# A change to a kernel

A Trainium2 kernel in raw Bass. Each change is traced through the code before it is run; then its result is given, and at the end why.

## The inputs

From the reference program:

~~~python
kernel_name = 'mk_gnn_resnorm_d1_gnn_r8_6ab0a4'
_drawn_inputs = setup_inputs
def setup_inputs(seed: int=0):
    np.random.seed(seed)
    _w = jnp.asarray
    def _rec_inputs():
        import jax
        import jax.numpy as jnp
        _gk = jax.random.key(seed)
        x = -0.0005121 + 1.001 * jax.random.normal(jax.random.fold_in(_gk, 1), (6250, 64), jnp.float32)
        src = jax.random.randint(jax.random.fold_in(_gk, 2), (200000,), 0, 6250, jnp.int32)
        dst = jax.random.randint(jax.random.fold_in(_gk, 3), (200000,), 0, 6250, jnp.int32)
        _o = jnp.argsort(dst, stable=True)
        src = src[_o]
        dst = dst[_o]
        return (x, src, dst)
    x, src, dst = _rec_inputs()
    def _L0_gnn_setup():
        import jax, jax.numpy as jnp
        import numpy as np
        N_NODES = 6250
        N_EDGES = 100000
        IN_CH = 64
        HID = 128
        OUT_CH = 64
        BN_EPS = 1e-05
        key = jax.random.key(seed)
        k = jax.random.split(key, 6)
        x = jax.random.normal(k[0], (N_NODES, IN_CH), dtype=jnp.float32)
        edge_index = jax.random.randint(k[1], (2, N_EDGES), 0, N_NODES, dtype=jnp.int64)
        gamma = jnp.ones((IN_CH,), dtype=jnp.float32)
        beta = jnp.zeros((IN_CH,), dtype=jnp.float32)
        W1 = jax.random.normal(k[2], (2 * IN_CH, HID), dtype=jnp.float32) * 0.05
        b1 = jnp.zeros((HID,), dtype=jnp.float32)
        W2 = jax.random.normal(k[3], (HID, OUT_CH), dtype=jnp.float32) * 0.05
        b2 = jnp.zeros((OUT_CH,), dtype=jnp.float32)
        return {'x': x, 'edge_index': edge_index, 'gamma': gamma, 'beta': beta, 'W1': W1, 'b1': b1, 'W2': W2, 'b2': b2}
    _L0_gnn_all = _L0_gnn_setup()
    _L0_gnn_in = {k: v for k, v in _L0_gnn_all.items() if k in ('gamma', 'beta', 'W1', 'b1', 'W2', 'b2')}
    del _L0_gnn_all
    return {'x': x, 'src': src, 'dst': dst, 'L0_gnn_gamma': _L0_gnn_in['gamma'], 'L0_gnn_beta': _L0_gnn_in['beta'], 'L0_gnn_W1': _L0_gnn_in['W1'], 'L0_gnn_b1': _L0_gnn_in['b1'], 'L0_gnn_W2': _L0_gnn_in['W2'], 'L0_gnn_b2': _L0_gnn_in['b2']}
def setup_inputs(seed=0):
    import zlib
    import numpy as np
    out = dict(_drawn_inputs(seed))
    spreads = {'L0_gnn_gamma': (1.0, 0.2),
     'L0_gnn_beta': (0.0, 0.504),
     'L0_gnn_b1': (0.0, 0.1),
     'L0_gnn_b2': (0.0, 0.1)}
    factors = {}
    for name, (base, spread) in spreads.items():
        noise = np.random.default_rng([zlib.crc32(name.encode()), seed]).standard_normal(out[name].shape)
        drawn = base * np.exp(spread * noise) if base else spread * noise
        out[name] = jnp.asarray(drawn.astype(out[name].dtype))
    for name, factor in factors.items():
        out[name] = (out[name] * factor).astype(out[name].dtype)
    return out
~~~

## The kernel

This version passes the check below. Parts that the changes do not touch are left out, as marked.

~~~python
import concourse.bass as bass
import concourse.mybir as mybir
import numpy as np
from contextlib import ExitStack
def edge_conv_program(nc, x, src, dst, gamma, beta, W1, b1, W2, b2, out):
    f32, i32, bf16 = mybir.dt.float32, mybir.dt.int32, mybir.dt.bfloat16
    ALU, ACT, AX = mybir.AluOpType, mybir.ActivationFunctionType, mybir.AxisListType
    P = 128
    N, C = x.shape
    E = src.shape[0]
    HID = W1.shape[1]
    C1 = C + 1
    TG = 4
    GE = TG * P
    WI = 2
    WE = WI * GE
    SL = 42
    NPC = 3
    SR = SL * NPC
    WB = 7
    NI = -(-E // (2 * WE)) * WI
    NW = -(-(NI // WI) // WB) * WB
    NI = NW * WI
    S = NW * WE
    BASE = (0, E - S)
    TILES = S // P
    SB = 112
# ... lines 28 to 33 stand in the diff
    REST = 8
    NX = 12
    NS = 4
    LB = NW - WB
    GROUPS = [(w, w + WB) for w in range(0, LB, WB)] + [(LB, NW - 2), (NW - 2, NW)]
    ROWS = 64 + SL
    SCALE = -(2.0 ** 112)
    EPS = 1e-5
# ... lines 42 to 48 stand in the diff
    for k in range(NI):
        if tiles == (len(picked) + 1) * TN:
            picked.append(k + 1)
        want = total * max(k - 1, 0) // (NI - REST) - tiles
        want = max(0, min(want, 8, (len(picked) + 1) * TN - tiles, total - tiles))
# ... lines 54 to 71 left out
    a_dram = nc.dram_tensor("a_dram", [N + SL, NPC, HID], bf16, kind="Internal").ap()
    xp_dram = nc.dram_tensor("xp_dram", [N + SL, C], f32, kind="Internal").ap()
    ctx = ExitStack()
    with ctx:
        def sb(name, shape, dt=f32):
            return ctx.enter_context(nc.sbuf_tensor(name, shape, dt))
        def pb(name, shape, dt=f32):
            return ctx.enter_context(nc.psum_tensor(name, shape, dt))
        def sem(name):
            return ctx.enter_context(nc.semaphore(name))
        ident = sb("ident", [P, P])
        ones = sb("ones", [P, P])
        eps_col = sb("eps_col", [P, 1])
# ... lines 85 to 88 left out
        slot_rep = sb("slot_rep", [1, SR])
        slot_key = sb("slot_key", [P, 1])
# ... lines 91 to 94 left out
        dst_r = sb("dst_r", [NW, 2, WE + 2], i32)
        win_key = sb("win_key", [NW, 2])
        win_pick = sb("win_pick", [NW, 2])
# ... lines 98 to 101 left out
        first_a = sb("first_a", [1, 2, NW + 1], i32)
        first_o = sb("first_o", [1, 2, NW + 1], i32)
        first_f = sb("first_f", [1, 2, NW + 1])
# ... lines 105 to 109 left out
        tail_far = sb("tail_far", [P, WB])
        xtab = sb("xtab", [P, NPC, TN, C], bf16)
# ... lines 112 to 120 stand in the diff
        bias1 = sb("bias1", [HID, 1])
        b2b = sb("b2b", [P, C])
        gam = sb("gam", [P, 1])
        bet = sb("bet", [P, 1])
        bn = sb("bn", [P, 6])
        oh = sb("oh", [P, NOH, 2 * GE], bf16)
        node0 = sb("node0", [P, 1])
        minus_key = sb("minus_key", [P, 1])
        xs = sb("xs", [P, NX, TG, 2, C])
        kb = sb("kb", [P, NS, 2 * WE], bf16)
        rb = sb("rb", [P, NS, WE], bf16)
        aw = sb("aw", [SR, NS, 2, HID], bf16)
        hid = sb("hid", [HID, 2, 2, GE])
# ... lines 134 to 139 left out
        best = sb("best", [P, 1 + N])
# ... lines 141 to 149 left out
        yblk = sb("yblk", [P, C])
# ... lines 151 to 172 stand in the diff
        ps_acc = pb("ps_acc", [P, GE])
        ps_g = pb("ps_g", [P, GE])
        ps_r = pb("ps_r", [P, GE])
        ps_k = pb("ps_k", [P, GE])
        acc_v = ps_acc[0:ROWS, 0:WB * C1].rearrange("p (w c) -> p w c", c=C1)
# ... lines 178 to 203 stand in the diff
        order_ready, order_ps, flag_ready = sem("order_ready"), sem("order_ps"), sem("flag_ready")
# ... lines 205 to 211 stand in the diff
        key_in = [sem(f"key_in{s}") for s in range(NS)]
        rst_in = [sem(f"rst_in{s}") for s in range(NS)]
        aw_in = [sem(f"aw_in{s}") for s in range(NS)]
        xwin_in = sem("xwin_in")
        src_b_in, node_key_ready, node_ps = sem("src_b_in"), sem("node_key_ready"), sem("node_ps")
        oh_ready, segment_ps = sem("oh_ready"), sem("segment_ps")
# ... lines 218 to 223 left out
        end_step, end_sq, end_std, xwin_used = sem("end_step"), sem("end_sq"), sem("end_std"), sem("xwin_used")
        y_ready, y_out, tail_out = sem("y_ready"), sem("y_out"), sem("tail_out")
        g_in, g_pair_in, g_x_ps, g_x_sb = sem("g_in"), sem("g_pair_in"), sem("g_x_ps"), sem("g_x_sb")
        g_hid_ps, g_hid_sb, g_msg_ps, g_msg = sem("g_hid_ps"), sem("g_hid_sb"), sem("g_msg_ps"), sem("g_msg")
        g_col, g_merged, g_block, g_acc_ps, g_acc_sb = sem("g_col"), sem("g_merged"), sem("g_block"), sem("g_acc_ps"), sem("g_acc_sb")
        g_step, g_sq, g_std, g_x_in, g_y, g_out = sem("g_step"), sem("g_sq"), sem("g_std"), sem("g_x_in"), sem("g_y"), sem("g_out")
# ... lines 230 to 235 stand in the diff
            if N % P:
                body(N // P, N - P)
        def edge_tiles(eng, body):
            with eng.Fori(0, E // P) as i:
                body(i, i * P)
            if E % P:
                body(E // P, E - P)
        @block.sync
        def _(sp):
# ... lines 245 to 253 stand in the diff
            sp.dma_start(dst_r[97:NW, 0, :], overlapped(dst, 97 * WE - 1, NW - 97, WE + 2, WE)).then_inc(dst_in, 16)
            sp.dma_start(dst_r[0:96, 1, :], overlapped(dst, E - S - 1, 96, WE + 2, WE)).then_inc(dst_in, 16)
            sp.dma_start(dst_r[96:NW - 1, 1, :], overlapped(dst, E - S + 96 * WE - 1, NW - 97, WE + 2, WE)).then_inc(dst_in, 16)
            sp.dma_start(dst_r[NW - 1:NW, 1, 0:WE + 1], overlapped(dst, E - WE - 1, 1, WE + 1, WE)).then_inc(dst_in, 16)
            for h in range(2):
                tiles = src[BASE[h]:BASE[h] + S].rearrange("(b q e) -> q b e", q=SB, e=P)
                sp.dma_start(src_tv[0:SB, h, 1:NB, :], tiles[:, 1:NB, :]).then_inc(src_in, 16)
            def load_src(m):
                if m > 0:
                    sp.wait_ge(node_key_ready, m)
                for h in range(2):
                    e0 = BASE[h] + picked[m] * GE
# ... lines 266 to 271 left out
            sp.wait_ge(reset_ready, 1)
            sp.dma_start(reset_dram, reset[:, :, :].rearrange("w h e -> w (h e)")).then_inc(keys_out, 16)
# ... lines 274 to 285 stand in the diff
            sp.dma_start(xp_dram[xw:N, :], x[xw:N, :]).then_inc(xp_out, 16)
            sp.wait_ge(flag_ready, 1)
            windowed = sp.value_load(in_order[0:1, 0:1], min_val=0, max_val=1)
            def starts(ap, last):
# ... lines 290 to 309 left out
            def store_nodes(b):
                sp.wait_ge(y_ready, b + 1)
                for w in range(b * WB, (b + 1) * WB):
                    if w > 0:
                        sp.wait_ge(y_out, 32 * w)
                    firsts = starts(first_o[0:1, :, w], N - SL)
# ... lines 316 to 326 stand in the diff
                sp.wait_ge(xp_out, 48)
                load_nodes(0)
                segment = 2
                for w in range(NW):
# ... lines 331 to 340 left out
                sp.wait_ge(tail_out, 16 * WB)
# ... lines 342 to 349 stand in the diff
                    sp.wait_ge(g_y, b + 1)
                    sp.dma_start(out[bass.ds(first, P), :], yblk[:, :]).then_inc(g_out, 16)
                node_blocks(sp, node_block)
                sp.wait_ge(g_out, 16 + 16 * -(-N // P))
# ... lines 354 to 408 left out
        def _(act):
            act.wait_ge(pads_ready, 3)
            act.dma_start(first_a[:, 0, :], bass.AP(tensor=dst.tensor, offset=0, ap=[[0, 1], [WE, NW + 1], [1, 1]]),
                          allow_slow_non_contiguous=True).then_inc(win_in, 16)
            act.dma_start(first_a[:, 1, 0:NW], bass.AP(tensor=dst.tensor, offset=E - S, ap=[[0, 1], [WE, NW], [1, 1]]),
                          allow_slow_non_contiguous=True).then_inc(win_in, 16)
            for h in range(2):
# ... lines 416 to 463 stand in the diff
                    act.wait_ge(node_ps, m)
# ... lines 465 to 471 stand in the diff
            windowed = act.value_load(in_order[0:1, 0:1], min_val=0, max_val=1)
            with act.If(windowed == 1):
                def window_onehot(k):
                    w, i = divmod(k, WI)
                    s = w % NS
# ... lines 477 to 502 left out
                for k in range(NI + 2):
# ... lines 504 to 517 left out
                    if k < NI:
# ... lines 519 to 521 left out
                        for h in range(2):
# ... lines 523 to 528 stand in the diff
                        node_keys(segment)
# ... lines 530 to 557 left out
        def _(dve):
            done = [0]
            def chain(ins):
                done[0] += 1
                ins.then_inc(dve_step, 1)
                dve.wait_ge(dve_step, done[0])
# ... lines 564 to 577 left out
            dve.memset(runmax[:, 1, GE - 1:GE], SCALE).then_inc(ones_ready, 1)
            dve.memset(xwin[:, :, :], 0.0).then_inc(zeros_ready, 1)
            dve.memset(xs[:, 0, :, 1, :], 0.0).then_inc(zeros_ready, 1)
            dve.sem_inc(g_merged, 1)
            dve.wait_ge(consts_ready, 5)
# ... lines 583 to 655 stand in the diff
            chain(dve.tensor_scalar(order[:, 0:1], dst_r[0:1, 1, GE:GE + 1], -1.0, -1.0, ALU.mult, ALU.add))
            chain(dve.tensor_tensor(order[:, 2:3], order[:, 0:1], first_f[:, 0, NW:NW + 1], ALU.add))
# ... lines 658 to 667 stand in the diff
            dve.tensor_scalar(in_order[:, :], order[:, 6:7], 0.0, None, ALU.is_ge).then_inc(flag_ready, 1)
            chain(dve.memset(ps_acc[:, 0:GE - SL], 0.0))
            chain(dve.tensor_copy(slots_ps, slot_row[:, :]))
            dve.wait_ge(tail_ps, 1)
# ... lines 672 to 681 stand in the diff
                def take_nodes(m):
                    dve.wait_ge(node_key_ready, m + 1)
                    if m > 0:
                        dve.wait_ge(oh_ready, m * TN)
                    dve.tensor_copy(ps_k[0:PN, :], node_key.bitcast(f32)).then_inc(node_ps, 1)
                    dve.wait_ge(node_ps, m + 1)
                def x_rest_piece(g):
                    t0, t1 = g * TG, min(TN, g * TG + TG)
                    dve.wait_ge(x_hi, g + 1)
                    dve.tensor_tensor(xn[0:PN, t0:t1, :], xn[0:PN, t0:t1, :], xtab[0:PN, 0, t0:t1, :], ALU.subtract).then_inc(x_rest, 1)
                def x_lo_piece(g):
                    t0, t1 = g * TG, min(TN, g * TG + TG)
# ... lines 694 to 739 left out
                for k in range(NI + 2):
# ... lines 741 to 763 left out
                    if j >= 0:
                        if j + 1 < NI:
# ... lines 766 to 771 stand in the diff
                                          ALU.is_equal).then_inc(pick_ready, 1)
# ... lines 773 to 822 left out
        def _(pe):
            pe.wait_ge(consts_ready, 2)
            pe.wait_ge(src_f_ready, 1)
# ... lines 826 to 843 stand in the diff
                    for h in range(2):
# ... lines 845 to 891 stand in the diff
            windowed = pe.value_load(in_order[0:1, 0:1], min_val=0, max_val=1)
            with pe.If(windowed == 1):
                def select(n):
                    t = n % TN
                    if n < TN and t % TG == 0:
                        pe.wait_ge(x_lo, t // TG + 1)
                    pe.wait_ge(oh_ready, n + 1)
                    for w in range(NPC):
                        for h in range(2):
                            last = pe.matmul(ps_g[h * C:(h + 1) * C, :], xtab[0:PN, w, t, :], oh[0:PN, n % NOH, h * GE:(h + 1) * GE],
# ... lines 902 to 907 stand in the diff
                    for _ in range(fill[k][place] if k < NI else 0):
                        select(n)
                        n += 1
                def rows_across(k):
                    g = gathered.index(k)
                    pe.wait_ge(rows_in[g % NX], landed(g))
                    for t in range(TG):
                        last = pe.transpose(ps_x[:, t * P:(t + 1) * P], xs[:, g % NX, t, :, :].rearrange("p h c -> p (h c)"), ident[:, :])
# ... lines 916 to 918 left out
                for k in range(NI + 2):
                    select_some(k, 0)
                    j = k - 1
                    if 0 <= j < NI:
# ... lines 923 to 925 left out
                        for h in range(2):
                            last = pe.matmul(ps_m[h * C:(h + 1) * C, :], w2[:, :], hid[:, j % 2, h, :], start=True, stop=True)
                        last.then_inc(msg_ps, 1)
                    select_some(k, 1)
# ... lines 930 to 935 stand in the diff
                    if k < NI:
# ... lines 937 to 955 left out
                    if j >= 0:
# ... lines 957 to 963 left out
                        for t in range(TG):
                            for h in range(2):
                                last = pe.matmul(ps_acc[h * 64:h * 64 + SL, p * C1:(p + 1) * C1], pick[:, j % 2, t * 2 + h, :],
                                                 rows[:, j % 2, t * 2 + h, :], start=(i == 0 and t == 0),
                                                 stop=(i == WI - 1 and t == TG - 1))
# ... lines 969 to 974 stand in the diff
                    pe.wait_ge(consts_ready, 4)
                    pe.wait_ge(g_pair_in, gathered)
                    for side in range(2):
                        last = pe.transpose(ps_x[0:C, side * P:(side + 1) * P], pair[:, side, :], ident[:, :])
# ... lines 979 to 985 stand in the diff
                def node_block(b, first):
                    pe.wait_ge(g_acc_sb, b + 1)
                    pe.wait_ge(g_block, b + 1)
                    pe.transpose(ps_acc[:, 0:C1], msg[:, :], ident[0:C1, 0:C1]).then_inc(g_acc_ps, 1)
# ... lines 990 to 1004 left out
~~~

## The check

Each version is built for the chip and then run in the instruction-level simulator with its race detector on. The run must end, and the outputs must be finite and agree with the reference within bounds. A version can fail by a data race, a semaphore race, a deadlock, NaN or inf, wrong values, a read of memory that it has not written, or a refusal by the build. The simulator fills memory that was never written with NaN and refuses most reads of bytes that still belong to an earlier tile.

## Change 1, to the kernel above

~~~diff
--- before.py
+++ after.py
@@ -28,6 +28,9 @@
     NB = TILES // SB
     PN, TN = 125, N // 125
     XG = -(-TN // TG)
+    TH = TN // 2
+    AG = -(-TH // TG)
+    AU = 2 * AG
     NOH = 14
     AHEAD = 5
     PICKED = 26
@@ -42,7 +45,7 @@
     FAR = 1.0e6
     GT = -(-E // P)
     ND = 8
-    assert C == 64 and HID == P and S <= E < 2 * S and TILES == NB * SB and N == PN * TN and NW <= P
+    assert C == 64 and HID == P and S <= E < 2 * S and TILES == NB * SB and N == PN * TN and TN == 2 * TH and NW <= P
     assert E - S >= 1 and 2 * S - E >= GE and SB % TG == 0
     total = PICKED * TN
     picked, fill, tiles, taken_at = [], [], 0, []
@@ -112,9 +115,9 @@
         late = sb("late", [P, TN * C])
         part = sb("part", [P, C])
         part_sq = sb("part_sq", [P, C])
-        w_a = sb("w_a", [C, HID])
+        w_a = sb("w_a", [P, HID])
         w_b = sb("w_b", [P, HID])
-        w_ab = sb("w_ab", [C, HID])
+        w_ab = sb("w_ab", [P, HID])
         w_xs = sb("w_xs", [P, HID])
         w2 = sb("w2", [HID, C])
         b1c = sb("b1c", [HID, 1])
@@ -151,22 +154,25 @@
         src_tv = src_t[:, :].rearrange("p (h b e) -> p h b e", h=2, b=NB)
         src_b = src_t[0:PN, 0:2 * GE]
         xn = late[:, :].rearrange("p (t c) -> p t c", c=C)
+        xn_v = late[:, :].rearrange("p (q a) -> p q a", q=TH)
         xf = late[0:C, 0:2 * P]
         node_key = best[0:PN, 0:GE].bitcast(bf16)
         xg = best[:, GE:3 * GE].rearrange("p (u e) -> p u e", u=2)
         onehot = best[0:SR, 3 * GE:5 * GE].bitcast(bf16).rearrange("p (u h e) -> p u h e", u=2, h=2)
         pick = best[:, 5 * GE:5 * GE + 2 * TG * 2 * SL].rearrange("p (u n s) -> p u n s", u=2, s=SL)
-        a_st = oh[:, :, :].rearrange("p n e -> p (n e)")[:, 0:NS * TG * NPC * HID]\
-            .rearrange("p (s t w c) -> p s t w c", s=NS, t=TG, w=NPC)
+        a_st = oh[:, :, :].rearrange("p n e -> p (n e)")[:, 0:4 * TG * NPC * HID]\
+            .rearrange("p (s t h w c) -> p s t h w c", s=2, t=TG, h=2, w=NPC)
         keys, reset = oh[0:NW, NOH - 4:NOH - 2, :], oh[0:NW, NOH - 2:NOH, :]
         step = step_t[0:NW, :, :]
         sums = step_t[:, :, :].rearrange("p h e -> p (h e)")[0:ROWS, 0:WB * C].rearrange("p (w c) -> p w c", c=C)
         res, cen = part[:, :], part_sq[:, :]
-        xt = best[0:C, 0:N]
-        xc = kb[:, :, :].rearrange("p s e -> p (s e)").bitcast(f32)[0:PN, 0:TN * C].rearrange("p (t c) -> p t c", c=C)
+        xt = best[:, 0:TH * PN]
+        fold = best[:, TH * PN:TH * PN + P]
+        stat = best[:, TH * PN + P:TH * PN + P + 16]
+        squares = kb[:, :, :].rearrange("p s e -> p (s e)").bitcast(f32)[:, 0:TH * PN]
         src_f = rb[:, :, :].rearrange("p s e -> p (s e)").bitcast(f32)[0:SB, 0:2 * NB * P]\
             .rearrange("p (h b e) -> p h b e", h=2, b=NB)
-        last_r = hid[0:NW, :, :, :].rearrange("p a h e -> p a (h e)")
+        last_r = best[0:NW, 8 * GE:8 * GE + 2 * WE].rearrange("p (h e) -> p h e", h=2)
         ps_x = pb("ps_x", [P, GE])
         ps_h = pb("ps_h", [HID, 2, GE])
         ps_m = pb("ps_m", [P, GE])
@@ -178,26 +184,29 @@
         slots_ps = ps_acc[:, GE - SL:GE]
         slots_v = slots_ps.rearrange("p (a n) -> p a n", a=1).to_broadcast([P, TG * 2, SL])
         ps_xt = [ps_x, ps_k]
-        ps_a = [ps_x, ps_m, ps_k]
+        ps_a = [ps_x, ps_m, ps_k, ps_r]
         ps_order = ps_acc[0:1, 0:1]
         node_keys_ps = ps_k[0:PN, :].bitcast(bf16)
-        ps_sum = ps_g[:, 0:C]
-        ps_var = ps_g[:, 0:2]
-        ps_bias = ps_g[:, 0:1]
+        ps_sum = ps_g[:, 0:1]
+        ps_var = ps_g[:, 1:2]
+        ps_bias = ps_g[:, 2:3]
         ps_slot = ps_m[0:SR, 0:1]
         ps_tail = ps_m[0:ROWS, 0:WB + 1]
         ps_src = [ps_h[:, 0, :], ps_h[:, 1, :]]
+        X_PARTS = [(0, 3 * TG), (3 * TG, TH)]
         SRC_GROUPS = [(1, 3), (3, 5), (5, NB)]
         LAST_GROUPS = [(i, h) for i in range(WI) for h in range(2)]
         consts_ready, ones_ready, zeros_ready = sem("consts_ready"), sem("ones_ready"), sem("zeros_ready")
         cols_ready = sem("cols_ready")
         x_hi, x_rest, x_mid, x_lo = sem("x_hi"), sem("x_rest"), sem("x_mid"), sem("x_lo")
-        src_first, src_in, dst_in, x_in = sem("src_first"), sem("src_in"), sem("dst_in"), sem("x_in")
+        src_first, src_in, dst_in = sem("src_first"), sem("src_in"), sem("dst_in")
+        x_in = [sem(f"x_in{n}") for n in range(2)]
+        fold_sum_ready, warm = sem("fold_sum_ready"), sem("warm")
         win_in, par_in = sem("win_in"), sem("par_in")
         pads_ready = sem("pads_ready")
         src_f_ready, src_ps, src_ix_ready = sem("src_f_ready"), sem("src_ps"), sem("src_ix_ready")
         xt_ps, xt_sb = sem("xt_ps"), sem("xt_sb")
-        part_ready, sum_ps, xc_ready, sq_ready, var_ps = sem("part_ready"), sem("sum_ps"), sem("xc_ready"), sem("sq_ready"), sem("var_ps")
+        part_ready, sum_ps, mean_ready, sq_ready, var_ps = sem("part_ready"), sem("sum_ps"), sem("mean_ready"), sem("sq_ready"), sem("var_ps")
         std_in, std_ready, fold_ready, bias_ps, weights_ready = sem("std_in"), sem("std_ready"), sem("fold_ready"), sem("bias_ps"), sem("weights_ready")
         keys_ready, reset_ready, step_ready = sem("keys_ready"), sem("reset_ready"), sem("step_ready")
         last_r_ready, last_ps, last_ready = sem("last_r_ready"), sem("last_ps"), sem("last_ready")
@@ -205,7 +214,7 @@
         slot_ps, slot_key_ready = sem("slot_ps"), sem("slot_key_ready")
         firsts_ready, tail_ps, tail_ready = sem("firsts_ready"), sem("tail_ps"), sem("tail_ready")
         a_ps, a_hi, a_rest, a_mid, a_lo = sem("a_ps"), sem("a_hi"), sem("a_rest"), sem("a_mid"), sem("a_lo")
-        a_out = [sem(f"a_out{s}") for s in range(NS)]
+        a_out = [sem(f"a_out{s}") for s in range(2)]
         keys_out, xp_out = sem("keys_out"), sem("xp_out")
         dve_step = sem("dve_step")
         rows_in = [sem(f"rows_in{u}") for u in range(NX)]
@@ -230,6 +239,8 @@
         block = ctx.enter_context(nc.Block())
         def overlapped(ap, start, rows_, width, stride):
             return bass.AP(tensor=ap.tensor, offset=start, ap=[[stride, rows_], [1, width]])
+        def unit_tiles(u):
+            return min(TG, TH - u // 2 * TG)
         def node_blocks(eng, body):
             with eng.Fori(0, N // P) as b:
                 body(b, b * P)
@@ -245,9 +256,10 @@
             for h in range(2):
                 tiles = src[BASE[h]:BASE[h] + S].rearrange("(b q e) -> q b e", q=SB, e=P)
                 sp.dma_start(src_tv[0:SB, h, 0, :], tiles[:, 0, :]).then_inc(src_first, 16)
-            nodes = x.rearrange("(p t) c -> p t c", t=TN)
-            sp.dma_start(xn[0:112, :, :], nodes[0:112, :, :]).then_inc(x_in, 16)
-            sp.dma_start(xn[112:PN, :, :], nodes[112:PN, :, :]).then_inc(x_in, 16)
+            nodes = x.rearrange("(p q h) c -> p q (h c)", h=2, q=TH)
+            for n, (q0, q1) in enumerate(X_PARTS):
+                for p0, p1 in ((0, 112), (112, PN)):
+                    sp.dma_start(xn_v[p0:p1, q0:q1, :], nodes[p0:p1, q0:q1, :]).then_inc(x_in[n], 16)
             sp.wait_ge(pads_ready, 2)
             sp.dma_start(dst_r[0:1, 0, 1:WE + 2], overlapped(dst, 0, 1, WE + 1, WE)).then_inc(dst_in, 16)
             sp.dma_start(dst_r[1:97, 0, :], overlapped(dst, WE - 1, 96, WE + 2, WE)).then_inc(dst_in, 16)
@@ -274,12 +286,13 @@
             sp.wait_ge(zeros_ready, 2)
             sp.dma_start(a_dram[N:N + SL, :, :].rearrange("n w c -> n (w c)"), zeros[0:SL, :]).then_inc(keys_out, 16)
             sp.dma_start(xp_dram[N:N + SL, :], zeros_f[0:SL, :]).then_inc(xp_out, 16)
-            table = a_dram[0:N, :, :].rearrange("(p t) w c -> p t w c", t=TN)
-            for g in range(XG):
-                t0, t1 = g * TG, min(TN, g * TG + TG)
-                sp.wait_ge(a_lo, g + 1)
+            table = a_dram[0:N, :, :].rearrange("(p q h) w c -> p q (h w c)", h=2, q=TH)
+            for g in range(AG):
+                q0, q1 = g * TG, min(TH, g * TG + TG)
+                sp.wait_ge(a_lo, 2 * g + 2)
                 for p0, p1 in ((0, 112), (112, PN)):
-                    sp.dma_start(table[p0:p1, t0:t1, :, :], a_st[p0:p1, g % NS, 0:t1 - t0, :, :]).then_inc(a_out[g % NS], 16)
+                    sp.dma_start(table[p0:p1, q0:q1, :], a_st[p0:p1, g % 2, 0:q1 - q0, :, :, :].rearrange("p t h w c -> p t (h w c)"))\
+                        .then_inc(a_out[g % 2], 16)
             xw = 96 * (N // 96)
             sp.dma_start(xp_dram[0:xw, :].rearrange("(p t) c -> p (t c)", p=96),
                          x[0:xw, :].rearrange("(p t) c -> p (t c)", p=96)).then_inc(xp_out, 16)
@@ -316,11 +329,11 @@
                     for h in range(2):
                         sp.dma_start(out[bass.ds(firsts[h], SL), :], y[h * 64:h * 64 + SL, w % WB, :]).then_inc(y_out, 16)
             with sp.If(windowed == 1):
-                sp.wait_ge(weights_ready, 1)
+                sp.wait_ge(weights_ready, 2)
                 sp.wait_ge(src_ix_ready, 5)
                 sp.wait_ge(keys_out, 48)
-                for s in range(NS):
-                    sp.wait_ge(a_out[s], 32 * len(range(s, XG, NS)))
+                for s in range(2):
+                    sp.wait_ge(a_out[s], 32 * len(range(s, AG, 2)))
                 for w in range(NS):
                     load_window(w)
                 load_src(1)
@@ -342,8 +355,8 @@
             with sp.Else():
                 sp.wait_ge(keys_out, 48)
                 sp.wait_ge(xp_out, 48)
-                for s in range(NS):
-                    sp.wait_ge(a_out[s], 32 * len(range(s, XG, NS)))
+                for s in range(2):
+                    sp.wait_ge(a_out[s], 32 * len(range(s, AG, 2)))
                 def node_block(b, first):
                     sp.wait_ge(g_step, b * 6 + 2)
                     sp.dma_start(xblk[:, :], x[bass.ds(first, P), :]).then_inc(g_x_in, 16)
@@ -416,48 +429,55 @@
                 act.dma_start(w_b[h * C:(h + 1) * C, :], W1[C:2 * C, :]).then_inc(par_in, 16)
                 act.dma_start(gam[h * C:(h + 1) * C, :], gamma.rearrange("(c a) -> c a", a=1)).then_inc(par_in, 16)
                 act.dma_start(bet[h * C:(h + 1) * C, :], beta.rearrange("(c a) -> c a", a=1)).then_inc(par_in, 16)
-            act.dma_start(w_a[:, :], W1[0:C, :]).then_inc(par_in, 16)
+                act.dma_start(w_a[h * C:(h + 1) * C, :], W1[0:C, :]).then_inc(par_in, 16)
             act.dma_start(w2[:, :], W2).then_inc(par_in, 16)
             act.dma_start(b1c[:, :], b1.rearrange("(c a) -> c a", a=1)).then_inc(par_in, 16)
             act.dma_start(b2b[:, :], b2.rearrange("(a c) -> a c", a=1).to_broadcast([P, C])).then_inc(par_in, 16)
             act.sem_inc(g_out, 16)
             act.sem_inc(g_acc_sb, 1)
             act.sem_inc(g_step, 6)
-            for g in range(XG):
-                t0, t1 = g * TG, min(TN, g * TG + TG)
+            act.wait_ge(ones_ready, 3)
+            act.activation(bn[:, 2:3], eps_col[:, :], ACT.Sqrt).then_inc(warm, 1)
+            for g in range(AG):
+                q0, q1 = g * TG, min(TH, g * TG + TG)
                 act.wait_ge(xt_ps, g + 1)
-                act.activation(xt[:, t0 * PN:t1 * PN], ps_xt[g % 2][0:C, 0:(t1 - t0) * PN], ACT.Copy).then_inc(xt_sb, 1)
-            act.wait_ge(xc_ready, 1)
-            act.activation(xc, xc, ACT.Square).then_inc(sq_ready, 1)
-            for g in range(XG):
+                act.activation(xt[:, q0 * PN:q1 * PN], ps_xt[g % 2][:, 0:(q1 - q0) * PN], ACT.Copy, accum_out=stat[:, g:g + 1])\
+                    .then_inc(xt_sb, 1)
+            act.wait_ge(mean_ready, 1)
+            act.activation(squares, xt, ACT.Square, bias=stat[:, AG + 1:AG + 2], accum_out=stat[:, AG + 2:AG + 3]).then_inc(sq_ready, 1)
+            def x_hi_piece(g):
                 t0, t1 = g * TG, min(TN, g * TG + TG)
                 act.activation(xtab[0:PN, 0, t0:t1, :], xn[0:PN, t0:t1, :], ACT.Copy).then_inc(x_hi, 1)
+            for g in range(4):
+                x_hi_piece(g)
+            act.wait_ge(warm, 1)
             act.wait_ge(std_in, 1)
             act.activation(bn[:, 2:3], bn[:, 1:2], ACT.Sqrt).then_inc(std_ready, 1)
-            def split_hi(g):
-                t0, t1 = g * TG, min(TN, g * TG + TG)
-                act.wait_ge(a_ps, g + 1)
-                if g >= NS:
-                    act.wait_ge(a_out[g % NS], 32 * (g // NS))
-                act.activation(a_st[0:PN, g % NS, 0:t1 - t0, 0, :],
-                               ps_a[g % 3][0:PN, 0:(t1 - t0) * HID].rearrange("p (t c) -> p t c", c=HID), ACT.Copy).then_inc(a_hi, 1)
-            def split_mid(g):
-                t0, t1 = g * TG, min(TN, g * TG + TG)
-                act.wait_ge(a_rest, g + 1)
-                act.activation(a_st[0:PN, g % NS, 0:t1 - t0, 1, :],
-                               ps_a[g % 3][0:PN, 0:(t1 - t0) * HID].rearrange("p (t c) -> p t c", c=HID), ACT.Copy).then_inc(a_mid, 1)
-            split_hi(0)
-            for g in range(XG):
-                if g + 1 < XG:
-                    split_hi(g + 1)
-                split_mid(g)
+            def split_hi(u):
+                n = unit_tiles(u)
+                act.wait_ge(a_ps, u // 2 + 1)
+                if u >= 4 and u % 2 == 0:
+                    act.wait_ge(a_out[u // 2 % 2], 32 * (u // 4))
+                act.activation(a_st[0:PN, u // 2 % 2, 0:n, u % 2, 0, :],
+                               ps_a[u % 4][0:PN, 0:n * HID].rearrange("p (t c) -> p t c", c=HID), ACT.Copy).then_inc(a_hi, 1)
+            def split_mid(u):
+                n = unit_tiles(u)
+                act.wait_ge(a_rest, u + 1)
+                act.activation(a_st[0:PN, u // 2 % 2, 0:n, u % 2, 1, :],
+                               ps_a[u % 4][0:PN, 0:n * HID].rearrange("p (t c) -> p t c", c=HID), ACT.Copy).then_inc(a_mid, 1)
             act.wait_ge(step_ready, 1)
             act.activation(down[:, :, :], step[:, :, :], ACT.Relu, scale=-1.0, accum_out=order_col[:, :]).then_inc(order_ready, 1)
+            split_hi(0)
+            for u in range(AU):
+                if u + 1 < AU:
+                    split_hi(u + 1)
+                split_mid(u)
+            for g in range(4, XG):
+                x_hi_piece(g)
             last_v = last_key[:, :, :, :].rearrange("p (w i) t h -> p t w i h", i=WI)
-            for n, (i, h) in enumerate(LAST_GROUPS):
+            def last_piece(n, i, h):
                 act.wait_ge(last_ps, n + 1)
-                act.activation(last_v[:, :, :, i, h], ps_src[n % 2][:, 0:TG * NW].rearrange("p (t w) -> p t w", w=NW),
-                               ACT.Copy).then_inc(last_ready, 1)
+                act.activation(last_v[:, :, :, i, h], ps_r[:, 0:TG * NW].rearrange("p (t w) -> p t w", w=NW), ACT.Copy).then_inc(last_ready, 1)
             def node_keys(m):
                 act.wait_ge(src_b_in, 32 * m + 32)
                 if m > 0:
@@ -465,7 +485,7 @@
                 act.activation(node_key, src_b, ACT.Identity, bias=node0[0:PN, :]).then_inc(node_key_ready, 1)
             act.wait_ge(cols_ready, 1)
             node_keys(0)
-            act.wait_ge(weights_ready, 1)
+            act.wait_ge(weights_ready, 2)
             act.wait_ge(ones_ready, 3)
             act.wait_ge(cols_ready, 2)
             act.wait_ge(flag_ready, 1)
@@ -523,6 +543,8 @@
                             act.activation(hid[:, k % 2, h, :], ps_h[:, h, :], ACT.Relu, bias=bias1[:, :]).then_inc(hid_sb, 1)
                     if k + 1 < NI:
                         window_onehot(k + 1)
+                    for n in range(2 * k, min(2 * k + 2, len(LAST_GROUPS))):
+                        last_piece(n, *LAST_GROUPS[n])
                     for g in range(2 * k, min(2 * k + 2, XG)):
                         x_mid_piece(g)
                     if segment < PICKED and k == first_step[segment - 1] + 1:
@@ -583,73 +605,66 @@
             dve.tensor_scalar(node0[:, :], part_col[:, :], -float(TN), 0.5, ALU.mult, ALU.add).then_inc(cols_ready, 1)
             chain(dve.tensor_scalar(upper[:, :], part_col[:, :], 64.0, -64.0, ALU.is_ge, ALU.mult))
             chain(dve.tensor_tensor(slot0[:, :], part_col[:, :], upper[:, :], ALU.add))
-            dve.wait_ge(x_in, 32)
-            dve.tensor_reduce(part[0:PN, :], xn[0:PN, :, :].rearrange("p t c -> p c t"), AX.X, ALU.add).then_inc(part_ready, 1)
-            dve.wait_ge(src_in, 32)
-            dve.tensor_copy(src_f[:, :, 1:NB, :], src_tv[0:SB, :, 1:NB, :]).then_inc(src_f_ready, 1)
+            for h in range(2):
+                dve.tensor_tensor(fold[:, h * C:(h + 1) * C], ident[:, 0:C], ident[:, C:P], ALU.add).then_inc(fold_sum_ready, 1)
+            dve.wait_ge(xt_sb, AG)
+            dve.tensor_reduce(stat[:, AG:AG + 1], stat[:, 0:AG], AX.X, ALU.add).then_inc(part_ready, 1)
             dve.wait_ge(sum_ps, 1)
-            dve.scalar_tensor_tensor(xc, ps_sum[0:PN, :].rearrange("p (a c) -> p a c", a=1).to_broadcast([PN, TN, C]), -1.0 / N,
-                                     xn[0:PN, :, :], ALU.mult, ALU.add).then_inc(xc_ready, 1)
+            dve.tensor_scalar(stat[:, AG + 1:AG + 2], ps_sum, -1.0 / N, None, ALU.mult).then_inc(mean_ready, 1)
+            dve.wait_ge(mean_ready, 1)
+            chain(dve.tensor_scalar(bn[:, 0:1], stat[:, AG + 1:AG + 2], -1.0, None, ALU.mult))
+            dve.wait_ge(slot_ps, 1)
+            dve.tensor_copy(slot_key[0:SR, :], ps_slot).then_inc(slot_key_ready, 1)
+            dve.wait_ge(slot_key_ready, 1)
+            dve.tensor_scalar(minus_key[0:SR, :], slot_key[0:SR, :], -1.0, None, ALU.mult).then_inc(cols_ready, 1)
+            dve.wait_ge(par_in, 176)
+            chain(dve.tensor_tensor(w_ab[:, :], w_a[:, :], w_b[:, :], ALU.subtract))
             dve.wait_ge(dst_in, 96)
             chain(dve.tensor_scalar(win_key[:, :], dst_r[:, :, 1:2].rearrange("w h a -> w (h a)"), -1.0, None, ALU.add))
             chain(dve.memset(win_key[0:1, 0:1], -1.0))
             for h in range(2):
                 dve.tensor_scalar(keys[:, h, :], dst_r[:, h, 1:WE + 1], win_key[:, h:h + 1], None, ALU.subtract).then_inc(keys_ready, 1)
             dve.tensor_tensor(step[:, :, :], dst_r[:, :, 1:WE + 2], dst_r[:, :, 0:WE + 1], ALU.subtract).then_inc(step_ready, 1)
-            dve.wait_ge(sq_ready, 1)
-            dve.tensor_reduce(part_sq[0:PN, :], xc.rearrange("p t c -> p c t"), AX.X, ALU.add).then_inc(part_ready, 1)
-            dve.wait_ge(step_ready, 1)
-            dve.tensor_scalar(reset[:, :, :], step[:, :, 0:WE], SCALE, None, ALU.mult).then_inc(reset_ready, 1)
+            dve.wait_ge(var_ps, 1)
+            dve.tensor_scalar(bn[:, 1:2], ps_var, 1.0 / N, EPS, ALU.mult, ALU.add).then_inc(std_in, 1)
+            dve.wait_ge(std_ready, 1)
+            chain(dve.reciprocal(bn[:, 3:4], bn[:, 2:3]))
+            chain(dve.tensor_tensor(bn[:, 4:5], bn[:, 3:4], gam[:, :], ALU.mult))
+            dve.tensor_scalar(w_ab[:, :], w_ab[:, :], bn[:, 4:5], None, ALU.mult).then_inc(fold_ready, 1)
+            chain(dve.tensor_tensor(bn[:, 3:4], bn[:, 0:1], bn[:, 4:5], ALU.mult))
+            dve.tensor_tensor(bn[:, 5:6], bet[:, :], bn[:, 3:4], ALU.subtract).then_inc(fold_ready, 1)
+            dve.tensor_scalar(w_xs[:, :], w_b[:, :], bn[:, 4:5], None, ALU.mult).then_inc(weights_ready, 1)
+            def split_rest(u):
+                n = unit_tiles(u)
+                bank = ps_a[u % 4][0:PN, 0:n * HID].rearrange("p (t c) -> p t c", c=HID)
+                dve.wait_ge(a_hi, u + 1)
+                dve.tensor_tensor(bank, bank, a_st[0:PN, u // 2 % 2, 0:n, u % 2, 0, :], ALU.subtract).then_inc(a_rest, 1)
+            def split_lo(u):
+                n = unit_tiles(u)
+                bank = ps_a[u % 4][0:PN, 0:n * HID].rearrange("p (t c) -> p t c", c=HID)
+                dve.wait_ge(a_mid, u + 1)
+                dve.tensor_tensor(a_st[0:PN, u // 2 % 2, 0:n, u % 2, 2, :], bank, a_st[0:PN, u // 2 % 2, 0:n, u % 2, 1, :],
+                                  ALU.subtract).then_inc(a_lo, 1)
             def take_src(n):
                 b0, b1 = SRC_GROUPS[n]
                 dve.wait_ge(src_ps, n + 2)
                 dve.tensor_copy(src_ix[:, b0:b1, :, :],
                                 ps_src[(n + 1) % 2][:, 0:(b1 - b0) * 2 * SB].rearrange("p (b h q) -> p b q h", h=2, q=SB))\
                     .then_inc(src_ix_ready, 1)
-            take_src(0)
-            take_src(1)
-            dve.wait_ge(var_ps, 1)
-            dve.tensor_scalar(bn[:, 1:2], ps_var[:, 0:1], 1.0 / N, EPS, ALU.mult, ALU.add).then_inc(std_in, 1)
-            chain(dve.tensor_scalar(bn[:, 0:1], ps_var[:, 1:2], 1.0 / N, None, ALU.mult))
-            dve.wait_ge(std_ready, 1)
-            dve.wait_ge(par_in, 160)
-            chain(dve.reciprocal(bn[:, 3:4], bn[:, 2:3]))
-            chain(dve.tensor_tensor(bn[:, 4:5], bn[:, 3:4], gam[:, :], ALU.mult))
-            chain(dve.tensor_tensor(bn[:, 3:4], bn[:, 0:1], bn[:, 4:5], ALU.mult))
-            chain(dve.tensor_tensor(bn[:, 5:6], bet[:, :], bn[:, 3:4], ALU.subtract))
-            chain(dve.tensor_tensor(w_ab[:, :], w_a[:, :], w_b[0:C, :], ALU.subtract))
-            chain(dve.tensor_scalar(w_ab[:, :], w_ab[:, :], bn[0:C, 4:5], None, ALU.mult))
-            dve.tensor_scalar(w_xs[:, :], w_b[:, :], bn[:, 4:5], None, ALU.mult).then_inc(fold_ready, 1)
-            def split_rest(g):
-                n = (min(TN, g * TG + TG) - g * TG) * HID
-                bank = ps_a[g % 3][0:PN, 0:n].rearrange("p (t c) -> p t c", c=HID)
-                dve.wait_ge(a_hi, g + 1)
-                dve.tensor_tensor(bank, bank, a_st[0:PN, g % NS, 0:n // HID, 0, :], ALU.subtract).then_inc(a_rest, 1)
-            def split_lo(g):
-                n = (min(TN, g * TG + TG) - g * TG) * HID
-                bank = ps_a[g % 3][0:PN, 0:n].rearrange("p (t c) -> p t c", c=HID)
-                dve.wait_ge(a_mid, g + 1)
-                dve.tensor_tensor(a_st[0:PN, g % NS, 0:n // HID, 2, :], bank, a_st[0:PN, g % NS, 0:n // HID, 1, :],
-                                  ALU.subtract).then_inc(a_lo, 1)
-            dve.wait_ge(xt_ps, XG)
+            dve.wait_ge(step_ready, 1)
+            dve.tensor_scalar(reset[:, :, :], step[:, :, 0:WE], SCALE, None, ALU.mult).then_inc(reset_ready, 1)
             split_rest(0)
-            for g in range(XG):
-                if g + 1 < XG:
-                    split_rest(g + 1)
-                split_lo(g)
-            take_src(2)
+            for u in range(AU):
+                if u + 1 < AU:
+                    split_rest(u + 1)
+                if u == 0:
+                    dve.wait_ge(src_in, 32)
+                    dve.tensor_copy(src_f[:, :, 1:NB, :], src_tv[0:SB, :, 1:NB, :]).then_inc(src_f_ready, 1)
+                split_lo(u)
+                if u in (3, 5, 7):
+                    take_src((u - 3) // 2)
             dve.wait_ge(bias_ps, 1)
             dve.tensor_tensor(bias1[:, :], ps_bias, b1c[:, :], ALU.add).then_inc(weights_ready, 1)
-            dve.wait_ge(win_in, 32)
-            chain(dve.memset(first_a[:, 0, 0:1], 0))
-            chain(dve.tensor_copy(first_f[:, :, :], first_a[:, :, :]))
-            chain(dve.tensor_copy(first_o[:, :, :], first_a[:, :, :]))
-            chain(dve.tensor_copy(first_o[:, 1, 0:1], first_a[:, 0, NW:NW + 1]))
-            chain(dve.tensor_copy(win_pick[:, :], win_key[:, :]))
-            chain(dve.tensor_scalar(win_pick[0:1, 1:2], first_f[:, 0, NW:NW + 1], -1.0, None, ALU.add))
-            for h in range(2):
-                chain(dve.tensor_scalar(last_r[:, h, :], dst_r[:, h, 1:WE + 1], win_pick[:, h:h + 1], None, ALU.subtract))
-                dve.scalar_tensor_tensor(last_r[:, h, :], step[:, h, 1:WE + 1], 0.0, last_r[:, h, :], ALU.is_gt, ALU.mult).then_inc(last_r_ready, 1)
             chain(dve.tensor_tensor(span[:, :, :], first_f[:, :, 1:NW + 1], first_f[:, :, 0:NW], ALU.subtract))
             chain(dve.tensor_reduce(order[:, 0:1], span[:, :, :].rearrange("a h w -> a (h w)"), AX.X, ALU.max))
             chain(dve.tensor_scalar(order[:, 1:2], order[:, 0:1], -1.0, float(SL - 1), ALU.mult, ALU.add))
@@ -658,10 +673,6 @@
             chain(dve.tensor_scalar(order[:, 0:1], first_f[:, 0, LB - 1:LB], -1.0, -float(SL), ALU.mult, ALU.add))
             chain(dve.tensor_tensor(order[:, 3:4], order[:, 0:1], first_f[:, 0, NW:NW + 1], ALU.add))
             chain(dve.tensor_scalar(order[:, 4:5], first_f[:, 1, LB - 1:LB], -1.0, float(N - SL), ALU.mult, ALU.add))
-            dve.wait_ge(slot_ps, 1)
-            dve.tensor_copy(slot_key[0:SR, :], ps_slot).then_inc(slot_key_ready, 1)
-            dve.wait_ge(slot_key_ready, 1)
-            dve.tensor_scalar(minus_key[0:SR, :], slot_key[0:SR, :], -1.0, None, ALU.mult).then_inc(cols_ready, 1)
             dve.wait_ge(order_ps, 1)
             chain(dve.tensor_scalar(order[:, 5:6], ps_order, -1.0, None, ALU.mult))
             chain(dve.tensor_reduce(order[:, 6:7], order[:, 1:6], AX.X, ALU.min))
@@ -672,10 +683,15 @@
             chain(dve.tensor_scalar(tail_f[0:ROWS, :], ps_tail[:, 0:WB], slot0[0:ROWS, :], None, ALU.add))
             chain(dve.tensor_tensor(tail_far[0:ROWS, :], tail_f[0:ROWS, :], ps_tail[:, 1:WB + 1], ALU.is_ge))
             dve.scalar_tensor_tensor(tail_ix[0:ROWS, :], tail_far[0:ROWS, :], FAR, tail_f[0:ROWS, :], ALU.mult, ALU.add).then_inc(tail_ready, 1)
-            dve.wait_ge(last_ready, len(LAST_GROUPS))
+            chain(dve.tensor_copy(win_pick[:, :], win_key[:, :]))
+            chain(dve.tensor_scalar(win_pick[0:1, 1:2], first_f[:, 0, NW:NW + 1], -1.0, None, ALU.add))
+            dve.wait_ge(a_ps, AG)
+            for h in range(2):
+                chain(dve.tensor_scalar(last_r[:, h, :], dst_r[:, h, 1:WE + 1], win_pick[:, h:h + 1], None, ALU.subtract))
+                dve.scalar_tensor_tensor(last_r[:, h, :], step[:, h, 1:WE + 1], 0.0, last_r[:, h, :], ALU.is_gt, ALU.mult).then_inc(last_r_ready, 1)
             dve.wait_ge(keys_out, 48)
-            for s in range(NS):
-                dve.wait_ge(a_out[s], 32 * len(range(s, XG, NS)))
+            for s in range(2):
+                dve.wait_ge(a_out[s], 32 * len(range(s, AG, 2)))
             dve.wait_ge(flag_ready, 1)
             windowed = dve.value_load(in_order[0:1, 0:1], min_val=0, max_val=1)
             with dve.If(windowed == 1):
@@ -766,6 +782,8 @@
                             dve.wait_ge(msg_ps, j + 2)
                         else:
                             dve.wait_ge(turn_ps, j + 1)
+                        if j == 0:
+                            dve.wait_ge(last_ready, len(LAST_GROUPS))
                         dve.tensor_tensor(pick[:, j % 2, :, :], slots_v,
                                           last_key[:, j, :, :].rearrange("p t h -> p (t h)")
                                           .rearrange("p (n a) -> p n a", a=1).to_broadcast([P, TG * 2, SL]),
@@ -826,18 +844,23 @@
             for h in range(2):
                 last = pe.transpose(ps_src[0][:, h * SB:(h + 1) * SB], src_f[:, h, 0, :], ident[0:SB, 0:SB])
             last.then_inc(src_ps, 1)
-            pe.wait_ge(x_in, 32)
-            for g in range(XG):
-                t0, t1 = g * TG, min(TN, g * TG + TG)
+            for g in range(AG):
+                q0, q1 = g * TG, min(TH, g * TG + TG)
+                for n in range(2):
+                    if q0 == X_PARTS[n][0]:
+                        pe.wait_ge(x_in[n], 32)
                 if g >= 2:
                     pe.wait_ge(xt_sb, g - 1)
-                for t in range(t0, t1):
-                    last = pe.transpose(ps_xt[g % 2][0:C, (t - t0) * PN:(t - t0 + 1) * PN], xn[0:PN, t, :], ident[0:PN, 0:PN])
+                for q in range(q0, q1):
+                    last = pe.transpose(ps_xt[g % 2][:, (q - q0) * PN:(q - q0 + 1) * PN], xn_v[0:PN, q, :], ident[0:PN, 0:PN])
                 last.then_inc(xt_ps, 1)
-                if g == 3:
-                    pe.wait_ge(ones_ready, 1)
-                    pe.wait_ge(part_ready, 1)
-                    pe.matmul(ps_sum, ones[0:PN, :], part[0:PN, :], start=True, stop=True).then_inc(sum_ps, 1)
+            pe.wait_ge(fold_sum_ready, 2)
+            pe.wait_ge(part_ready, 1)
+            pe.matmul(ps_sum, fold, stat[:, AG:AG + 1], start=True, stop=True).then_inc(sum_ps, 1)
+            pe.wait_ge(consts_ready, 4)
+            pe.matmul(ps_slot, slot_rep[:, :], ones[0:1, 0:1], start=True, stop=True).then_inc(slot_ps, 1)
+            pe.wait_ge(sq_ready, 1)
+            pe.matmul(ps_var, fold, stat[:, AG + 2:AG + 3], start=True, stop=True).then_inc(var_ps, 1)
             def transpose_src(n):
                 b0, b1 = SRC_GROUPS[n]
                 for b in range(b0, b1):
@@ -845,47 +868,38 @@
                         c0 = ((b - b0) * 2 + h) * SB
                         last = pe.transpose(ps_src[(n + 1) % 2][:, c0:c0 + SB], src_f[:, h, b, :], ident[0:SB, 0:SB])
                 last.then_inc(src_ps, 1)
-            pe.wait_ge(src_f_ready, 2)
-            transpose_src(0)
-            pe.wait_ge(src_ix_ready, 2)
-            transpose_src(1)
-            pe.wait_ge(part_ready, 2)
-            for col, of in ((0, part_sq), (1, part)):
-                for h in range(2):
-                    last = pe.matmul(ps_var[h * C:(h + 1) * C, col:col + 1], of[0:PN, :], ones[0:PN, 0:1], start=True, stop=True)
-            last.then_inc(var_ps, 1)
-            pe.wait_ge(src_ix_ready, 3)
-            transpose_src(2)
+            def table_tiles(g):
+                q0, q1 = g * TG, min(TH, g * TG + TG)
+                if g >= 2:
+                    pe.wait_ge(a_lo, 2 * g - 2)
+                for q in range(q0, q1):
+                    for h in range(2):
+                        last = pe.matmul(ps_a[(2 * g + h) % 4][0:PN, (q - q0) * HID:(q - q0 + 1) * HID],
+                                         xt[h * C:(h + 1) * C, q * PN:(q + 1) * PN], w_ab[h * C:(h + 1) * C, :], start=True, stop=True)
+                last.then_inc(a_ps, 1)
+            pe.wait_ge(slot_key_ready, 1)
             pe.wait_ge(fold_ready, 1)
-            pe.matmul(ps_bias, w_a[:, :], bn[0:C, 5:6], start=True, stop=True).then_inc(bias_ps, 1)
-            pe.wait_ge(xt_sb, XG)
-            for g in range(XG):
-                t0, t1 = g * TG, min(TN, g * TG + TG)
-                if g >= 3:
-                    pe.wait_ge(a_lo, g - 2)
-                for t in range(t0, t1):
-                    last = pe.matmul(ps_a[g % 3][0:PN, (t - t0) * HID:(t - t0 + 1) * HID], xt[:, t * PN:(t + 1) * PN], w_ab[:, :],
-                                     start=True, stop=True)
-                last.then_inc(a_ps, 1)
-            pe.wait_ge(a_lo, XG)
-            pe.wait_ge(consts_ready, 4)
-            pe.matmul(ps_slot, slot_rep[:, :], ones[0:1, 0:1], start=True, stop=True).then_inc(slot_ps, 1)
-            pe.wait_ge(src_ix_ready, 5)
-            for n, (i, h) in enumerate(LAST_GROUPS):
-                pe.wait_ge(last_r_ready, h + 1)
-                if n >= 2:
-                    pe.wait_ge(last_ready, n - 1)
-                for t in range(TG):
-                    e0 = (i * TG + t) * P
-                    last = pe.transpose(ps_src[n % 2][:, t * NW:(t + 1) * NW], last_r[:, h, e0:e0 + P], ident[0:NW, 0:NW])
-                last.then_inc(last_ps, 1)
+            table_tiles(0)
+            pe.wait_ge(fold_ready, 2)
+            pe.matmul(ps_bias, w_a[0:C, :], bn[0:C, 5:6], start=True, stop=True).then_inc(bias_ps, 1)
+            for g in range(AG):
+                if g + 1 < AG:
+                    table_tiles(g + 1)
+                if g == 0:
+                    pe.wait_ge(src_f_ready, 2)
+                    transpose_src(0)
+                if g == 1:
+                    pe.wait_ge(src_ix_ready, 2)
+                    transpose_src(1)
+                if g == 4:
+                    pe.wait_ge(src_ix_ready, 3)
+                    transpose_src(2)
             pe.wait_ge(order_ready, 1)
             pe.matmul(ps_order, order_col[:, :], ones[0:NW, 0:1], start=True, stop=True).then_inc(order_ps, 1)
             pe.wait_ge(slot_key_ready, 1)
             pe.matmul(ps_tail[0:64, :], ones[0:1, 0:64], first_f[:, 0, LB:NW + 1], start=True, stop=True)
             pe.matmul(ps_tail[64:ROWS, :], ones[0:1, 0:SL], first_f[:, 1, LB:NW + 1], start=True, stop=True).then_inc(tail_ps, 1)
-            pe.wait_ge(weights_ready, 1)
-            pe.wait_ge(last_ready, len(LAST_GROUPS))
+            pe.wait_ge(weights_ready, 2)
             pe.wait_ge(tail_ready, 1)
             pe.wait_ge(ones_ready, 4)
             pe.wait_ge(flag_ready, 1)
@@ -902,6 +916,14 @@
                                              start=(t == 0 and w == 0), stop=(t == TN - 1 and w == NPC - 1))
                     if t == TN - 1:
                         last.then_inc(segment_ps, 1)
+                def last_piece(m, i, h):
+                    pe.wait_ge(last_r_ready, h + 1)
+                    if m >= 1:
+                        pe.wait_ge(last_ready, m)
+                    for t in range(TG):
+                        e0 = (i * TG + t) * P
+                        last = pe.transpose(ps_r[:, t * NW:(t + 1) * NW], last_r[:, h, e0:e0 + P], ident[0:NW, 0:NW])
+                    last.then_inc(last_ps, 1)
                 n = 0
                 def select_some(k, place):
                     nonlocal n
@@ -930,6 +952,8 @@
                     j = k - 2
                     if j >= 0:
                         pe.wait_ge(run_ready, j + 1)
+                        if j == 0:
+                            pe.wait_ge(last_ready, len(LAST_GROUPS))
                         for t in range(TG):
                             last = pe.transpose(ps_r[:, t * P:(t + 1) * P], runmax[:, j % 2, t * P:(t + 1) * P], ident[:, :])
                         last.then_inc(turn_ps, 1)
@@ -969,6 +993,8 @@
                         if j == GROUPS[group][1] * WI - 1:
                             last.then_inc(acc_ps, 1)
                     select_some(k, 3)
+                    for m in range(2 * k, min(2 * k + 2, len(LAST_GROUPS))):
+                        last_piece(m, *LAST_GROUPS[m])
             with pe.Else():
                 def edge_tile(i, first):
                     gathered = pe.to_reg(i * 32 + 32)
@@ -979,7 +1005,7 @@
                     last.then_inc(g_x_ps, 1)
                     pe.wait_ge(g_x_sb, i + 1)
                     pe.matmul(ps_h[:, 0, 0:P], w_xs[0:C, :], xf[:, 0:P], start=True, stop=False)
-                    pe.matmul(ps_h[:, 0, 0:P], w_ab[:, :], xf[:, P:2 * P], start=False, stop=True).then_inc(g_hid_ps, 1)
+                    pe.matmul(ps_h[:, 0, 0:P], w_ab[0:C, :], xf[:, P:2 * P], start=False, stop=True).then_inc(g_hid_ps, 1)
                     pe.wait_ge(g_hid_sb, i + 1)
                     pe.matmul(ps_m[0:C, 0:P], w2[:, :], hid[:, 0, 0, 0:P], start=True, stop=True).then_inc(g_msg_ps, 1)
                 edge_tiles(pe, edge_tile)
~~~

### Trace

1. Hunks in order.
 - Constants: TH = TN // 2 = 25 (N = 6250, PN = 125, TN = 50), AG = 7, AU = 14, and the assert TN == 2*TH.
 - Buffers: `w_a` and `w_ab` grow to 128 partitions. `xt` becomes best[:, 0:3125]; `fold` is best[3125:3253]; `stat` is best[3253:3269]. `squares` lies over `kb`, `last_r` moves from `hid` to best[4096:6144], and `a_st` has 2 slots of (t, h, w, c).
 - PSUM: `ps_a` gains `ps_r`; `ps_sum`, `ps_var` and `ps_bias` are columns 0, 1 and 2 of `ps_g`.
 - Semaphores: `x_in` becomes two; `fold_sum_ready`, `warm` and `mean_ready` are new; `a_out` becomes two; `weights_ready` reaches 2.
 - SP loads x in two parts and stores the table by pairs. ACT, DVE and PE are reordered, and `last_piece` moves into the windowed loop.

2. Layout. `nodes = x.rearrange("(p q h) c -> p q (h c)")` puts node p*50+2q+h in xn_v[p, q, h*64+c]. This equals xn[p, 2q+h], so the view `xn` keeps its meaning. The transpose of xn_v[0:125, q, :] gives 128 rows (h, c) by 125 columns, and 4*125 = 500 columns fit one bank. Groups g = 0..6 cover q 0..25, the last holding one tile. X_PARTS is (0,12), (12,25): PE waits for part 0 at g = 0 and part 1 at g = 3 (q0 = 12). Each part has two DMAs, so 32 is its full count. Does ACT's `x_hi_piece` read xn without a wait? It follows `mean_ready`, which follows all seven `xt_ps`, which follow both parts.

3. Statistics. ACT writes xt and stat[:, g]. DVE waits `xt_sb` AG = 7 and sums seven columns into stat[:, 7]. `fold` is ident[:, 0:64] + ident[:, 64:128] in both halves, so fold.T @ stat adds the two halves and returns the total to all 128 rows. The mean column is stat[:, 8] = -sum/N. Square with that bias sums into stat[:, 9]. Columns reach 10 of 16. Does DVE read `stat` while ACT is still writing? Both the accumulator output and the main output belong to the instruction that increments. Does `accum_out` start from zero or keep earlier contents? The Trainium skill (activation tables) says it adds results along the free dimension into the accumulator; the existing `down` use has the same form, with no initialisation. xt width is 25*125 = 3125, all written (6*500 + 125).
 `ident` for the fold write: `consts_ready` 5 is awaited by DVE earlier, and `ident` carries PE transposes after 2.

4. Is best[:, 3125:3269] free at that time? `best` is 6251 columns. `last_r` at 4096..6144 needs WE = 1024, so 2048 columns, inside 6251. The early DVE lines are partly omitted; of the names that the printed ones write, none besides these is in `best`. `squares` spans 3125 f32; kb holds NS*2*WE = 8192 bf16 = 4096 f32, so it fits. kb is next written by load_window, after SP waits `weights_ready` 2, downstream of sq_ready. xc was 3200 wide in the same place.

5. Variance. ps_g columns 0, 1, 2 are one bank written by PE at different times with start=True. The `ps_var` matmul clears bits, not data, so sum data survives. Can PE write ps_g while DVE reads it? `ps_sum` is read before `mean_ready`; ACT's square follows it, then `sq_ready`, then PE's `ps_var`. Ordered. DVE reads `ps_var` then increments `std_in`; `ps_bias` follows `fold_ready` 2. Ordered. `ps_slot` goes into ps_m, read by DVE under `slot_ps`, and PE waits `slot_key_ready` 1 before table_tiles(0) writes ps_m. Closed.

6. bn columns. ACT's warm-up writes bn[:, 2:3], waits `warm` 1, then writes it again: ordered. DVE reads bn[:, 2:3] at `std_ready` 1. bn[:, 3:4] is rewritten after the chained read. The `w_ab` scale reads bn[:, 4:5] after a chain; the following multiply only reads it. Then bn[:, 5:6] follows a chain. The `bn[:, 0:1]` is +sum/N, the mean, since it negates -sum/N. Sign: bias = beta - mean*g, right. `fold_ready` 1 is w_ab and 2 is bn5; both come from one in-order engine with a chain wait between.
 w_xs then increments `weights_ready` to 1, bias1 to 2. Both increments are on DVE instructions and 2 is their total, so a wait of 2 is unambiguous.
 par_in: each half loads w_b, gam, bet and w_a (8), with w2, b1c and b2b: 11 DMAs = 176. Before it was 160 = 10. Agrees.

7. ps_a banks. Pair g uses units 2g, 2g+1, banks 0/1 (ps_x, ps_m) or 2/3 (ps_k, ps_r). Table_tiles(g >= 2) waits a_lo 2g-2, meaning units 0..2g-3, which are the pairs through g-2. Right. First use of ps_x and ps_k: the xt transposes were read by ACT before `part_ready`. For h = 0 and 1, PE alternates lhsT partitions 0..63 and 64..127, i.e. different row tiles. Do they write the same bank? h = 0 goes to bank 2g%4 and h = 1 to the next bank, so each row tile has its own bank, which meets the Trainium skill (PSUM): different row tiles may not access the same bank at the same time. Within one pair each h keeps its bank. Across pairs the banks 0 and 2 are always row tile 0, 1 and 3 always row tile 64.
 `ps_bias` uses w_a[0:C] and bn[0:C] into ps_g: previous writer ps_var completed through DVE.

8. Split pipeline. ACT split_hi(u) waits a_ps u//2+1. Slot u//2%2 is reused by u = 4 (waiting a_out[0] 32), u = 6 (a_out[1] 32), u = 8 (a_out[0] 64), u = 10 (a_out[1] 64), u = 12 (96). Odd u follow their even partner on ACT. SP stores pair g at a_lo 2g+2, 2 DMAs each = 32. Final totals: a_out[0] has g = 0, 2, 4, 6 = 128; a_out[1] 96; `len(range(s, AG, 2))` gives 4 and 3. DVE's lo for a unit writes after hi for its pair, and is covered by ACT's wait through a_hi. Do DVE and ACT touch the same bank? hi(u) → rest(u) → mid(u) → lo(u) are chained. hi(u+1) works on another bank.
 a_st size: 4*4*3*128 = 6144 bf16; oh rows are 14*1024 = 14336; keys start at 10240. No overlap.

9. Deadlock trace. ACT: `step_ready` then split_hi(0), hi(1), mid(0) (needs rest 1). DVE: reset, rest(0) (a_hi 1), rest(1) (a_hi 2), then src_f, lo(0). ACT hi(2) needs a_ps 2: PE issues table_tiles(1) before transpose_src(0). Fine. DVE at u = 3 runs take_src(0), waiting src_ps 2: PE posts it after table_tiles(1), src_f_ready 2. At u = 3 DVE has done rest(4), needing a_ps 3, table_tiles(2), which needs a_lo 2 and is issued at PE g = 1 after transpose_src(0). Good; then PE waits src_ix_ready 2. Is increment 1 the first copy and take_src(0) the second? Yes by the unchanged thresholds. transpose_src(1) writes ps_src[0], whose first copy is awaited. DVE u = 3 done, PE g = 1 passes only if src_ix_ready 2 arrives from the omitted first copy or take_src(0); take_src(0) depends only on transpose_src(0).
 u = 5: rest(6) needs table_tiles(3), a_lo 4, issued at PE g = 2; fine. take_src(1) waits src_ps 3, met. u = 7: rest(8) needs table_tiles(4) at PE g = 3, a_lo 6, met. take_src(2) needs src_ps 4: PE g = 4 first runs table_tiles(5), a_lo 8, where lo(7) precedes take_src(2). Then src_ix_ready 3 is met. No cycle. SP's a_lo waits come after reset/keys stores, `reset_ready` 1 comes before the splits, and `zeros_ready` is early. Closed.

10. Removed block on firsts. The old DVE lines `dve.wait_ge(win_in, 32)`, `memset(first_a[:, 0, 0:1], 0)`, and the copies into first_f and first_o disappear. The added lines restore only the two `win_pick` lines. Yet `span` still reads first_f, PE's ps_tail reads first_f, and SP reads `starts(first_o[0:1, :, w], ...)`. Is there another writer? The hunk headers leave no unprinted change between -523 (+543, offset 20 growing to 22) and -583 (+605, offset 22), and the printed new hunk holds all 66 of its lines. So these copies are nowhere on DVE's new path. A second writer could only sit in the left-out unchanged lines, such as the GPSIMD part; no printed line shows one. The removed `tensor_copy(first_f...)` is the only printed writer.

11. Following that: the first reader on DVE is `tensor_tensor(span, first_f[:, :, 1:NW + 1], first_f[:, :, 0:NW], subtract)`, right after bias1. `first_f` is its own `sb("first_f", [1, 2, NW + 1])`, aliased by nothing printed, so its bytes hold the never-written fill. If the read is let through, NaN goes into span and order. The unwritten read comes before the flag and the branch on it. PE's `ps_tail` then reads first_f as well. Its `slot_key_ready` wait formerly followed the copies and now comes early, so it orders nothing about first_f either.

12. Remaining places. `last_r` in best[4096:6144] is written after `a_ps` AG, when PE's reads of xt are done; pick, at 2560..3232, lies below it, as do onehot and xg. PE `last_piece` m = 0..3 runs at k = 0, 1 in ps_r; DVE's pick at j == 0 and PE's run transpose at j == 0 both fall at k = 2 or later for PE, after pieces 2 and 3 are issued at k = 1. ACT issues its pieces at k = 0, 1 before needing them. No cycle shows. ps_r's earlier split readers finish before the `a_out` totals DVE awaits. All of this is reached after step 11.

13. Weighing: layout, counts, banks and pipeline close. The certain fault on the printed lines is that first_f and first_o lose their writer while span, ps_tail and the window starts still read them. It is met on every schedule at DVE's span instruction. The forecast is a read of never-written SBUF; the symptom could also be named as NaN.

Verdict before the run: it reads memory that it has not written, or goes out of bounds (chance of passing: 7 in 100).

### Result

The version read memory that it had not written, or went out of bounds.

~~~text
RuntimeError: Attempt to read data for sbuf tensor first_f (id: 28) accessed memory that's uninitialized
~~~

## Why change 1 failed

Another version passed the same check. Against the failing version:

~~~diff
--- before.py
+++ after.py
@@ -665,6 +665,12 @@
                     take_src((u - 3) // 2)
             dve.wait_ge(bias_ps, 1)
             dve.tensor_tensor(bias1[:, :], ps_bias, b1c[:, :], ALU.add).then_inc(weights_ready, 1)
+            dve.wait_ge(win_in, 32)
+            chain(dve.memset(first_a[:, 0, 0:1], 0))
+            chain(dve.tensor_copy(first_f[:, :, :], first_a[:, :, :]))
+            dve.sem_inc(firsts_ready, 1)
+            chain(dve.tensor_copy(first_o[:, :, :], first_a[:, :, :]))
+            chain(dve.tensor_copy(first_o[:, 1, 0:1], first_a[:, 0, NW:NW + 1]))
             chain(dve.tensor_tensor(span[:, :, :], first_f[:, :, 1:NW + 1], first_f[:, :, 0:NW], ALU.subtract))
             chain(dve.tensor_reduce(order[:, 0:1], span[:, :, :].rearrange("a h w -> a (h w)"), AX.X, ALU.max))
             chain(dve.tensor_scalar(order[:, 1:2], order[:, 0:1], -1.0, float(SL - 1), ALU.mult, ALU.add))
@@ -896,7 +902,8 @@
                     transpose_src(2)
             pe.wait_ge(order_ready, 1)
             pe.matmul(ps_order, order_col[:, :], ones[0:NW, 0:1], start=True, stop=True).then_inc(order_ps, 1)
-            pe.wait_ge(slot_key_ready, 1)
+            pe.wait_ge(firsts_ready, 1)
+            pe.wait_ge(a_lo, AU)
             pe.matmul(ps_tail[0:64, :], ones[0:1, 0:64], first_f[:, 0, LB:NW + 1], start=True, stop=True)
             pe.matmul(ps_tail[64:ROWS, :], ones[0:1, 0:SL], first_f[:, 1, LB:NW + 1], start=True, stop=True).then_inc(tail_ps, 1)
             pe.wait_ge(weights_ready, 2)
~~~

The change deletes the DVE block that waited `win_in`, zeroed `first_a[:, 0, 0:1]` and ran `dve.tensor_copy(first_f[:, :, :], first_a[:, :, :])`; of that block only the two `win_pick` lines and the `last_r` loop come back. `first_f` is its own `sb(...)` tensor and no printed line writes it any more, but DVE's `span` and `win_pick`, and PE's `ps_tail` matmuls, still read it.

The rule as it applies here, `first_f` written before it is read, is the message's. The message names the tensor, not the reader. PE is likely first: `slot_key_ready` now comes early, and `table_tiles(6)` needs only `a_lo` 10, while DVE reaches `span` after `lo(13)`.

Hunk 1 restores the wait, the memset and the three copies, with `firsts_ready` raised after the chained copy of `first_f`. Hunk 2 makes PE wait for it. Both cure the fault.

Hunk 2's waits also remove a second, masked fault (not run). Unit 13 sits in `ps_a[1]`, which is `ps_m`, and `ps_tail` writes columns 0:8 of it while ACT and DVE may still be splitting it. In the kernel before the change `pe.wait_ge(a_lo, XG)` protected that.

A chip would be harmed: stale bytes would feed the order flag, the tail indices and the window starts. The Trainium skill on PSUM makes the bank overlap a collision error too.

The trace in hindsight. The forecast was right. Step 10 decided it, by noticing that the copies into `first_f` and `first_o` were not restored.

Step 13's "Layout, counts, banks and pipeline close" is false: PE's `ps_tail` writes `ps_m` while unit 13 (13 % 4 = 1) may still be in it, with PE awaiting no more than `a_lo` 10. In the passing version PE waits `a_lo` for `AU`.

Steps 11 and 13 put the first meeting at `span`; PE's matmul, which needs only `a_lo` 10, is likelier, and the message does not say.

Steps 9 and 10 leaned partly on left-out lines, for the first `src_ix` copy and for a possible other writer. The result settles the doubt about another writer. Step 9's "Yes by the unchanged thresholds" does not follow: the three `take_src` calls give three of the five `src_ix_ready` counts that SP awaits, so left-out lines give two, and `take_src(0)` is more plausibly the third, which fits the wait of 3 before `transpose_src(2)` reuses `ps_src[1]`. Step 10's "restore only the two `win_pick` lines" overlooks the `last_r` loop, which also comes back; it does not touch the forecast. The NaN path in step 11 was a guess, and was not run.

To carry over. When a reordering moves a block, list every tensor the removed lines wrote and find its new writer before each remaining reader; for each removed wait, such as `a_lo` before reuse of a PSUM bank, find what still orders the reuse.
